# A change to a kernel

A Trainium2 kernel in raw Bass. Each change is traced through the code before it is run; then its result is given, and at the end why.

## The inputs

From the reference program:

~~~python
kernel_name = 'mk_gnn_resnorm_d2_gnn_r8_8c7efd'
~~~

The reference program's inputs, by name, type and shape:

~~~text
x: float32 [6250, 160]
src: int32 [200000]
dst: int32 [200000]
edge_attr_4: float32 [200000, 4]
edge_attr_8: float32 [200000, 8]
node_vec1: float32 [6250, 1]
L0_gnn_W_sc_s: float32 [64, 64]
L0_gnn_W_sc_v: float32 [32, 32]
L0_gnn_W1_s: float32 [64, 64]
L0_gnn_W1_v: float32 [32, 32]
L0_gnn_W2_s: float32 [96, 64]
L0_gnn_W2_v: float32 [96, 32]
L0_gnn_W3: float32 [96, 1]
L0_gnn_fcW1: float32 [8, 64]
L0_gnn_fcW2: float32 [64, 192]
L1_gnn_W1: float32 [64, 64]
L1_gnn_W2: float32 [32, 64]
L1_gnn_W3: float32 [64, 32]
L1_gnn_W4: float32 [32, 32]
L1_gnn_W5: float32 [32, 32]
L1_gnn_Ws: float32 [64, 64]
L1_gnn_Wv: float32 [32, 32]
~~~

## The kernel

This version passes the check below. Parts that the changes do not touch are left out, as marked.

~~~python
from contextlib import ExitStack
import numpy as np
import concourse.bass as bass
from concourse import mybir
ALU = mybir.AluOpType
ACT = mybir.ActivationFunctionType
F32 = mybir.dt.float32
I32 = mybir.dt.int32
BF16 = mybir.dt.bfloat16
AX = mybir.AxisListType
P = 128
NODES, EDGES = 6250, 200000
MUL0, MUL1 = 64, 32
D = MUL0 + 3 * MUL1
NY = 4
RAD, HID = 8, 64
WNUM = 2 * MUL0 + 2 * MUL1
CH = 7
CHUNK = CH * P
NCH = -(-EDGES // CHUNK)
RING = 4
assert NCH % RING == 0
TILES = NCH * CH
EPAD = TILES * P
WIN = P // NY
FRONT = (CH + 1) // 2
SPAN = FRONT * P
G = 7
NT = -(-NODES // P)
NG = NT // G
PAIRS = [(a, b) for b in range(3) for a in range(3)]
TERMS = len(PAIRS) - 1
K_HALF = TERMS * RAD
assert 2 * K_HALF <= P
STEP_EDGES = RING * CHUNK
SUB = RAD * STEP_EDGES // P
XT_RING = 3
assert NG * G == NT and NG % XT_RING == 1
LOOPS = NCH // RING
ROW = NY * D
BLOCKS = ROW // P
PIECE = 512
TOTAL_ROWS = (LOOPS - 1) * PIECE
BATCH = 5
EARLY, LATE = 2, (LOOPS - 1) // BATCH - 2
EARLY_NODES = EARLY * BATCH * PIECE // NY
assert TOTAL_ROWS >= (NODES + WIN) * NY
PROD = 2 * D
OUTS = (1 + D, D)
INV3, INV6 = 1 / np.sqrt(3.0), 1 / np.sqrt(6.0)
MIX = 1 / np.sqrt(MUL0 + MUL1)
C1 = np.sqrt(3.0 / (MUL0 + 2 * MUL1))
LIN_S, LIN_V = 1 / np.sqrt(MUL0), 1 / np.sqrt(MUL1)
NEIGHBORS = 10.0
EPS = 1e-5
TURN = 2 * np.pi
TURN_HI = 6.28125
TURN_MID = float(np.float32(TURN - TURN_HI))
TURN_LO = float(TURN - TURN_HI - TURN_MID)
ROUND = 1.5 * 2.0**23
PI_IN = 3.1415925
def split_in_three(nc, dve, value, rest, parts):
    nc.vector.tensor_copy(parts[:, 0, :], value)
    dve.drain()
    nc.vector.tensor_tensor(rest, value, parts[:, 0, :], ALU.subtract)
    dve.drain()
    nc.vector.tensor_copy(parts[:, 1, :], rest)
    dve.drain()
    nc.vector.tensor_tensor(rest, rest, parts[:, 1, :], ALU.subtract)
    dve.drain()
    return nc.vector.tensor_copy(parts[:, 2, :], rest)
def store_parts(eng, keep, i, b, parts, stored):
    eng.dma_start(keep["radial_parts"].rearrange("(l a p j) -> l p a j", a=3, p=P, j=SUB)[
        bass.ds(i * 3 + b, 1)].rearrange("l p a j -> (l p) a j"), parts).then_inc(stored, 16)
def load_and_embed(nc, io, keep):
    with ExitStack() as ctx:
        def sb(name, shape, dt=F32):
            return ctx.enter_context(nc.sbuf_tensor(name, shape, dt))
        def sem(name):
            return ctx.enter_context(nc.semaphore(name))
        xt_a = sb("xt_a", [P, XT_RING, G * P])
        xt_b = sb("xt_b", [MUL1, XT_RING, G * P])
        embed_a = sb("embed_a", [P, 2, P])
        embed_b = sb("embed_b", [MUL1, 2, MUL1])
# ... lines 85 to 95 left out
        range_rows = sb("range_rows", [NCH // 2, 2, 2], I32)
        least = sb("least", [P, 2, 2 * LOOPS])
        banks = ctx.enter_context(nc.psum_tensor("embed_banks", [P, G, 512], F32))
        embed_in = sem("embed_in")
# ... lines 100 to 123 left out
        def _(sp):
            def load_columns(g):
                h, cols = g % XT_RING, slice(g * (G * P), (g + 1) * (G * P))
                sp.dma_start(xt_a[:, h, :], io["x_t"][0:P, cols]).then_inc(xt_in[h], 16)
                sp.dma_start(xt_b[:, h, :], io["x_t"][P:D, cols]).then_inc(xt_in[h], 16)
            def clear(k):
                rows = keep["total0"][k * (BATCH * PIECE):(k + 1) * (BATCH * PIECE), :]
                sp.dma_start(rows.rearrange("(k p r) f -> p k (r f)", p=P, r=PIECE // P),
                             keep["zeros"][:].unsqueeze(1).broadcast_to([P, BATCH, PIECE // P * D])
                             ).then_inc(keep["early_zeros"], 16)
            sp.dma_start(embed_a[:], io["embed_a"]).then_inc(embed_in, 16)
# ... lines 135 to 141 left out
            for i in range(2):
                sp.dma_start(raw[:, i * SUB:(i + 1) * SUB], io["radial"][i]).then_inc(raw_in, 16)
            for g in range(XT_RING, NG):
                sp.wait_ge(embedded, (g - XT_RING + 1) * G)
                load_columns(g)
# ... lines 147 to 150 left out
            sp.wait_ge(zeros_made, 1)
            clear(0)
            sp.wait_ge(rows_stored, 16 * NG)
            for k in range(1, EARLY):
                clear(k)
            sp.dma_start(keep["y"][:, TILES // 2:, :], io["y"][:, TILES // 2:, :]).then_inc(keep["y_in"], 16)
            sp.wait_ge(parts_stored, 32 * 3)
        @block.tensor
        def _(pe):
            pe.wait_ge(embed_scaled, 2)
            def embed_group(g, i, h):
                pe.wait_ge(xt_in[h], i * 32 + 32)
                for t in range(G):
                    pe.wait_ge(self_out, g * G + (t + 1))
                    out = banks[:, t, 0:2 * D].rearrange("p (a f) -> p a f", a=2)
                    cols = slice(t * P, t * P + P)
                    pe.matmul(out[:, :, 0:P], xt_a[:, h, cols], embed_a[:], start=True, stop=True)
                    pe.matmul(out[:, :, P:], xt_b[:, h, cols], embed_b[:], start=True, stop=True).then_inc(embedded, 1)
            with pe.Fori(0, NG // XT_RING) as i:
                for h in range(XT_RING):
                    embed_group(i * XT_RING + h, i, h)
            embed_group(NG - 1, NG // XT_RING, 0)
        @block.scalar
        def _(act):
            act.wait_ge(zeros_made, 1)
            nc.scalar.activation(warm[:], keep["zeros"][:, 0:1], ACT.Copy)
            act.wait_ge(attr_in, 16)
            with act.Fori(0, NG) as g:
                for t in range(G):
                    n = g * G + t
# ... lines 181 to 185 left out
                act.dma_start(keep["src_table"].rearrange("(t p) f -> p t f", p=P)[:, bass.ds(g * G, G), :],
                              keep["rows"][:, bass.ds(g * G, G), :]).then_inc(rows_stored, 16)
            act.wait_ge(rows_stored, 16 * NG)
        @block.vector
        def _(dve):
            nc.vector.memset(keep["zeros"][:], 0.0).then_inc(zeros_made, 1)
            nc.vector.memset(least[:], float(NODES))
            dve.sem_inc(self_out, G)
            dve.wait_ge(embed_in, 32)
            nc.vector.tensor_scalar(embed_a[0:MUL0], embed_a[0:MUL0], float(LIN_S), None, ALU.mult)
            nc.vector.tensor_scalar(embed_a[MUL0:], embed_a[MUL0:], float(LIN_V), None,
                                    ALU.mult).then_inc(embed_scaled, 1)
            nc.vector.tensor_scalar(embed_b[:], embed_b[:], float(LIN_V), None, ALU.mult).then_inc(embed_scaled, 1)
            dve.wait_ge(chunks_in, 16)
            nc.vector.tensor_reduce(range_rows[:, :, 0], dst_chunks[:], AX.X, ALU.min)
            nc.vector.tensor_reduce(range_rows[:, :, 1], dst_chunks[:], AX.X, ALU.max).then_inc(ranges_made, 1)
            dve.wait_ge(attr_in, 16)
            def take_self(groups):
                with dve.Fori(*groups) as g:
                    for t in range(G):
                        n = g * G + t
                        dve.wait_ge(rows_out, n + 1)
                        nc.vector.tensor_scalar(keep["sc"][:, bass.ds(n, 1), :].rearrange("p t f -> p (t f)"),
                                                banks[:, t, D:2 * D], keep["attr"][:, bass.ds(n, 1)], None,
                                                ALU.mult).then_inc(self_out, 1)
            take_self((0, 2))
# ... lines 212 to 216 left out
            dve.drain()
            nc.vector.tensor_reduce(least[:, 0, 0:LOOPS], keep["first_node"][:].rearrange("p (l r) -> p l r", r=RING),
                                    AX.X, ALU.min)
            reach, at = 1, 0
            while reach < LOOPS:
                dve.drain()
                nc.vector.tensor_tensor(least[:, 1 - at, 0:LOOPS], least[:, at, 0:LOOPS],
                                        least[:, at, reach:reach + LOOPS], ALU.min)
                reach, at = 2 * reach, 1 - at
            for first, then in ((1 / P, -(P - 1) / (2 * P)), (1.0, ROUND), (1.0, -ROUND)):
                dve.drain()
                nc.vector.tensor_scalar(least[:, at, 0:LOOPS], least[:, at, 0:LOOPS], first, then, ALU.mult, ALU.add)
            dve.drain()
            nc.vector.tensor_copy(keep["ready"][:], least[:, at, 0:LOOPS])
            take_self((3, 4))
            dve.wait_ge(dst_in, 16)
            nc.vector.tensor_copy(keep["dst"][:], dst_int[:])
            take_self((4, 5))
            dve.wait_ge(weights_in, 16 * len(weights))
            nc.vector.tensor_scalar(keep["fc2"][:], keep["fc2"][:], float(1 / np.sqrt(HID)), None, ALU.mult)
            split_in_three(nc, dve, fc1_rows[:], fc1_rest[:], fc1_parts)
            dve.drain()
            nc.vector.tensor_scalar(fc1_rows[:], fc1_parts[:, 0, :], fc1_masks[:, 0:1], None, ALU.mult)
            dve.drain()
            nc.vector.scalar_tensor_tensor(fc1_rows[:], fc1_parts[:, 1, :], fc1_masks[:, 1:2], fc1_rows[:],
# ... lines 242 to 247 left out
            dve.drain()
            nc.vector.tensor_scalar(keep["map0"][:, :, 0:1], keep["map0"][:, :, 0:1], 0.1, None, ALU.mult)
            take_self((5, NG))
        @block.gpsimd
        def _(pool):
# ... lines 253 to 266 left out
def sum_over_edges(nc, io, keep, layer, result=None):
    weighted = layer == 0
    table = keep["src_table"] if weighted else keep["x1_table"]
    total = keep["total0"] if weighted else keep["total1"]
    width = PROD if weighted else D
    with ExitStack() as ctx:
        def sb(name, shape, dt=F32):
            return ctx.enter_context(nc.sbuf_tensor(f"{name}{layer}", shape, dt))
        def sem(name):
            return ctx.enter_context(nc.semaphore(f"{name}{layer}"))
        def psum(name, shape):
            return ctx.enter_context(nc.psum_tensor(f"{name}{layer}", shape, F32))
# ... lines 279 to 291 left out
        turn_bank = psum("turn_bank", [P, 512])
        map_bank = psum("map_bank", [P, 512])
        if weighted:
            product = sb("product", [P, 2, CH, PROD])
            radial = sb("radial", [2 * K_HALF, 2, SPAN], BF16)
            raw = sb("raw", [P, SUB])
            rest = sb("rest", [P, SUB])
            parts = sb("parts", [P, 3, SUB], BF16)
            hidden = sb("hidden", [2 * HID, SPAN])
            hid_bank = psum("hid_bank", [2 * HID, 512])
            w_banks = psum("w_banks", [P, 4, 512])
        rows_in = [sem(f"rows_in_slot{q}_") for q in range(RING)]
        indices_ready = sem("indices_ready")
        gathers_begun = sem("gathers_begun")
        radial_in = [sem("radial_in_even"), sem("radial_in_odd")]
        hid_ready = sem("hid_ready")
        hid_active = sem("hid_active")
        w_ready = sem("w_ready")
        w_used = sem("w_used")
        chunk_summed = sem("chunk_summed")
        spread_ready = sem("spread_ready")
        more_spread = sem("more_spread")
        window_ready = sem("window_ready")
        window_added = sem("window_added")
        slab_in = sem("slab_in")
        slab_stored = sem("slab_stored")
        all_stored = sem("all_stored")
        late_rows_seen = sem("late_rows_seen")
        totals_complete = sem("totals_complete")
        sums_in = sem("sums_in")
        transposed = sem("transposed")
        turned_out = sem("turned_out")
        mapped = sem("mapped")
        results_out = sem("results_out")
        relus_used = sem("relus_used")
        var_ready = sem("var_ready")
        std_ready = sem("std_ready")
        normed = sem("normed")
        result_stored = sem("result_stored")
        zeros_in_loop = sem("zeros_in_loop")
        next_zeros = sem("next_zeros")
        x_in = sem("x_in")
        raw_in = sem("raw_in")
        split = sem("split")
        parts_stored = sem("parts_stored")
        block = ctx.enter_context(nc.Block())
        node_map = keep["map0"] if weighted else keep["map1"]
        outs = OUTS[layer]
        results = map_bank[:, P:P + outs]
        banks_of = [[0, 1], [4, 5], [6], [2, 3]]
        NB = len(banks_of)
        def node_counter(eng, name):
            counter = eng.alloc_register(f"{name}{layer}")
            eng.reg_mov(counter, 0)
            return counter
        def tile_of(eng, counter):
            return eng.snap(counter, min_val=0, max_val=NT - 1)
        def if_ready(eng, i, counter, work):
            ready = eng.value_load(keep["ready"][0:1, bass.ds(i, 1)])
            tile = tile_of(eng, counter)
            with eng.If(ready > tile):
                work(tile)
                eng.reg_add(counter, counter, 1)
        def if_begun(eng, begun, counter, work):
            first, tile = eng.snap(begun), tile_of(eng, counter)
            with eng.If(first > tile):
                work(tile)
                eng.reg_add(counter, counter, 1)
        def over_rest(eng, counter, *works):
            with eng.Fori(tile_of(eng, counter), NT) as tile:
                for work in works:
                    work(tile)
        def over_chunks(eng, step):
            with eng.Fori(0, NCH // RING - 1) as i:
                for h in range(RING):
                    step(i * RING + h, i, h)
            for h in range(RING):
                step(NCH - RING + h, NCH // RING - 1, h)
        def is_last(c, ahead):
            return isinstance(c, int) and c + ahead >= NCH
        def lap(i, h, ring):
            return i * (RING // ring) + (h // ring + 1)
        def bounds(eng, c, addressed=False):
            known = dict(min_val=0, max_val=NODES - 1) if addressed else {}
            lo = eng.value_load(keep["ranges"][0:1, bass.ds(c * 2, 1)], **known)
            hi = eng.value_load(keep["ranges"][0:1, bass.ds(c * 2 + 1, 1)], **known)
            return lo, hi
        def stage_indices(copy, c, h):
            copy(indices[:, h, :], keep["src"][:, bass.ds(c * CH, CH)]).then_inc(indices_ready, 1)
        @block.gpsimd
        def _(pool):
            def gather(c, h):
                pool.wait_ge(indices_ready, c + 1)
                pool.sem_inc(gathers_begun, 1)
                for k in range(CH):
                    pool.indirect_dma_start(
                        gathered[:, h, k, :], None, table,
                        bass.IndirectOffsetOnAxis(indices[:, h, k:k + 1], axis=0),
                    ).then_inc(rows_in[h], 16)
            for c in range(RING):
                gather(c, c)
            def gather_ahead(c, i, h):
                if is_last(c, RING):
                    return
                if weighted:
                    pool.wait_ge(w_used, (c + 1) * NB)
                else:
                    pool.wait_ge(chunk_summed, c + 1)
                gather(c + RING, h)
            over_chunks(pool, gather_ahead)
        @block.sync
        def _(sp):
            passes = sp.alloc_register(f"sp_passes{layer}")
            sp.reg_mov(passes, 0)
            if weighted:
                sp.wait_ge(keep["early_zeros"], 16 * EARLY)
            sp.dma_start(slab[:], total[0:P, :]).then_inc(slab_stored, 16)
            begun = node_counter(sp, "sp_begun")
            def load_node(tile):
                n = sp.snap(passes)
                sp.wait_ge(slab_stored, n * 16 + 16)
                sp.sem_inc(totals_complete, 1)
                sp.wait_ge(transposed, tile + 1)
                sp.dma_start(sums[:], total[0:NT * P * NY, :].rearrange("(t p d) f -> t p (d f)", p=P, d=NY)[
                    bass.ds(tile, 1)].rearrange("t p f -> p (t f)")).then_inc(sums_in, 16)
            def add_windows(c, early=False):
                lo, hi = bounds(sp, c, addressed=True)
                if early:
                    with sp.If(hi >= EARLY_NODES - WIN):
                        sp.wait_ge(zeros_in_loop, 16 * BATCH * LATE)
                        sp.sem_inc(late_rows_seen, 1)
                with sp.Fori(lo, hi + 1, WIN) as base:
                    n = sp.snap(passes)
                    rows = total[bass.ds(base * NY, P), :]
                    sp.wait_ge(slab_stored, n * 16 + 16)
                    sp.dma_start(slab[:], rows).then_inc(slab_in, 16)
                    sp.wait_ge(window_added, n + 2)
                    sp.dma_start(rows, slab[:]).then_inc(slab_stored, 16)
                    sp.reg_add(passes, passes, 1)
            def loop_step(i, early=False):
                if_ready(sp, i, begun, load_node)
                for h in range(RING):
                    add_windows(i * RING + h, early)
            if weighted:
                with sp.Fori(0, LATE) as i:
                    loop_step(i, early=True)
                sp.wait_ge(zeros_in_loop, 16 * BATCH * LATE)
            with sp.Fori(LATE if weighted else 0, LOOPS) as i:
                loop_step(i)
            over_rest(sp, begun, load_node)
            n = sp.snap(passes)
            sp.wait_ge(slab_stored, n * 16 + 16)
            sp.sem_inc(all_stored, 1)
        @block.tensor
        def _(pe):
            def make_hidden(c, i, h):
                pe.wait_ge(radial_in[h % 2], lap(i, h, 2) * 16)
                if not (isinstance(c, int) and c == 0):
                    pe.wait_ge(hid_active, c)
                pe.matmul(hid_bank[:, 0:SPAN], keep["fc1"][:], radial[:, h % 2, :],
                          start=True, stop=True).then_inc(hid_ready, 1)
            def make_weights(c):
                pe.wait_ge(hid_active, c + 1)
                for banks, tiles in (((0, 1), (0, 4, 1, 5)), ((2, 3), (6, 2, 3))):
                    if not (isinstance(c, int) and c == 0):
                        pe.wait_ge(w_used, (c - 1) * NB + (banks[1] + 1))
                    for k in tiles:
                        b = next(b for b in banks if k in banks_of[b])
                        j = banks_of[b].index(k)
                        part = slice(0, HID) if k < FRONT else slice(HID, 2 * HID)
                        at = k % FRONT * P
                        mm = pe.matmul(w_banks[:, b, j * WNUM:(j + 1) * WNUM], hidden[part, at:at + P],
                                       keep["fc2"][part, :], start=True, stop=True)
                        if k == banks_of[b][-1]:
                            mm.then_inc(w_ready, 1)
            passes = pe.alloc_register(f"pe_passes{layer}")
            extra = pe.alloc_register(f"pe_extra{layer}")
            pe.reg_mov(passes, 0)
            pe.reg_mov(extra, 0)
            def sum_window(h, n, made, count):
                pe.wait_ge(window_added, n + 1)
                pe.wait_ge(made, count + 1)
                for k in range(CH):
                    mm = pe.matmul(window[:, 0:width], spread[:, h % 2, k, :],
                                   product[:, h % 2, k, :] if weighted else gathered[:, h, k, :],
                                   start=(k == 0), stop=(k == CH - 1))
                mm.then_inc(window_ready, 1)
                pe.reg_add(passes, passes, 1)
            def sum_windows(c, i, h):
                if not weighted:
                    pe.wait_ge(rows_in[h], lap(i, h, RING) * (16 * CH))
                sum_window(h, pe.snap(passes), spread_ready, c)
                lo, hi = bounds(pe, c)
                with pe.If(hi - lo >= WIN):
                    with pe.Fori(lo + WIN, hi + 1, WIN):
                        sum_window(h, pe.snap(passes), more_spread, pe.snap(extra))
                        pe.reg_add(extra, extra, 1)
            def turn_node(tile):
                pe.wait_ge(sums_in, tile * 16 + 16)
                pe.wait_ge(results_out, tile + 1)
                for k in range(BLOCKS):
                    out = turn_bank[:, k * P:(k + 1) * P] if k < BLOCKS - 1 else map_bank[:, 0:P]
                    mm = pe.transpose(out, sums[:, k * P:(k + 1) * P], keep["identity"][:])
                mm.then_inc(transposed, 1)
            def map_node(tile):
                pe.wait_ge(turned_out, tile + 1)
                for k in range(BLOCKS):
                    mm = pe.matmul(results, turned[:, k * P:(k + 1) * P], node_map[:, k, :],
                                   start=(k == 0), stop=(k == BLOCKS - 1))
                mm.then_inc(mapped, 1)
            begun, done = node_counter(pe, "pe_begun"), node_counter(pe, "pe_done")
            pe.sem_inc(transposed, 1)
            if weighted:
                make_hidden(0, 0, 0)
                make_weights(0)
                make_hidden(1, 0, 1)
            def step(c, i, h):
                if weighted and not is_last(c, 1):
                    make_weights(c + 1)
                if weighted and not is_last(c, 2):
                    make_hidden(c + 2, i, h + 2)
                sum_windows(c, i, h)
                if h == 1:
                    if_ready(pe, i, begun, turn_node)
                if h == 2:
                    if_begun(pe, begun, done, map_node)
# ... lines 518 to 520 left out
        def _(act):
            def turn_out(tile):
                act.wait_ge(transposed, tile + 2)
                nc.scalar.copy(turned[:, 0:512], turn_bank[:])
                nc.scalar.copy(turned[:, 512:], map_bank[:, 0:P]).then_inc(turned_out, 1)
            def take_results(tile):
                act.wait_ge(mapped, tile + 1)
                if weighted:
                    nc.scalar.copy(keep["rows"][:, bass.ds(tile, 1), :].rearrange("p t f -> p (t f)"), results[:, 1:])
                    nc.scalar.copy(keep["angle"][:, bass.ds(tile, 1)], results[:, 0:1]).then_inc(results_out, 1)
                else:
                    act.wait_ge(relus_used, tile + 1)
                    nc.scalar.activation(relus[:], results, ACT.Relu).then_inc(results_out, 1)
            begun, done = node_counter(act, "act_begun"), node_counter(act, "act_done")
            act.sem_inc(results_out, 1)
            if not weighted:
                closed = node_counter(act, "act_closed")
                def close_node(tile):
                    act.wait_ge(var_ready, tile + 1)
                    nc.scalar.activation(norm[:, 1:2], norm[:, 0:1], ACT.Sqrt).then_inc(std_ready, 1)
                    act.wait_ge(normed, tile + 1)
                    act.dma_start(result.rearrange("(t p) f -> p t f", p=P)[:, bass.ds(tile, 1), :],
                                  keep["rows"][:, bass.ds(tile, 1), :]).then_inc(result_stored, 16)
                for c in range(RING):
                    stage_indices(nc.scalar.copy, c, c)
                def stage_ahead(c, i, h):
                    if not is_last(c, RING):
                        act.wait_ge(rows_in[h], lap(i, h, RING) * (16 * CH))
                        stage_indices(nc.scalar.copy, c + RING, h)
                    if h == 1:
                        if_ready(act, i, begun, turn_out)
                    if h == 2:
                        if_begun(act, begun, done, take_results)
                    if h == 3:
                        if_begun(act, begun, closed, close_node)
                over_chunks(act, stage_ahead)
                over_rest(act, begun, turn_out, take_results, close_node)
                act.wait_ge(result_stored, 16 * NT)
                return
            def load_radial(i, h):
                i, h = i + h // RING, h % RING
                if h == 0 and not isinstance(i, int):
                    act.wait_ge(parts_stored, i * 48)
                at = i * (len(PAIRS) * RAD * STEP_EDGES) + h * CHUNK
                rows = keep["radial_parts"][bass.ds(at, K_HALF * STEP_EDGES)].rearrange("(k e) -> k e", e=STEP_EDGES)
                act.dma_start(radial[:, h % 2, :],
                              rows[:, 0:2 * SPAN].rearrange("k (b e) -> b k e", b=2)).then_inc(radial_in[h % 2], 16)
            load_radial(0, 0)
            load_radial(0, 1)
            def activate(c, i, h):
                if not (isinstance(c, int) and c == 0):
                    act.wait_ge(w_ready, c * NB)
                act.wait_ge(hid_ready, c + 1)
                nc.scalar.activation(hidden[:], hid_bank[:, 0:SPAN], ACT.Silu,
                                     scale=float(1 / np.sqrt(RAD))).then_inc(hid_active, 1)
                if not is_last(c, 2):
                    load_radial(i, h + 2)
            def clear(table, at):
                return act.dma_start(table[bass.ds(at, PIECE), :].rearrange("(p r) f -> p (r f)", p=P),
                                     keep["zeros"][:])
            def loop_step(i, late=False, group=None):
                if group is not None:
                    act.dma_start(keep["x"][:, bass.ds(group * G, G), :],
                                  io["x"][:, bass.ds(group * G, G), :]).then_inc(x_in, 16)
                act.dma_start(raw[:], io["radial"].rearrange("l p j -> p l j")[:, bass.ds(i + 2, 1), :].rearrange(
                    "p l j -> p (l j)")).then_inc(raw_in, 16)
                for h in range(1, RING + 1):
                    activate(i * RING + h, i, h)
                    if h == 2:
                        clear(keep["total1"], i * PIECE).then_inc(next_zeros, 16)
                    if late:
                        for k in (0, 1) if h == 1 else (h,):
                            clear(total, (i * BATCH + (EARLY * BATCH + k)) * PIECE).then_inc(zeros_in_loop, 16)
                    if h == 2:
                        act.wait_ge(split, i + 1)
                    if h >= 2:
                        store_parts(act, keep, i + 2, h - 2, parts[:], parts_stored)
                    if h == 3:
                        if_ready(act, i, begun, turn_out)
                    if h == 4:
                        if_begun(act, begun, done, take_results)
            activate(0, 0, 0)
            with act.Fori(0, LATE) as i:
                loop_step(i, late=True)
            with act.Fori(LATE, LATE + NG) as i:
                loop_step(i, group=i - LATE)
            with act.Fori(LATE + NG, LOOPS - 1) as i:
                loop_step(i)
            act.wait_ge(parts_stored, 48 * LOOPS)
            for h in range(1, RING):
                activate(NCH - RING + h, LOOPS - 1, h)
            if_ready(act, LOOPS - 1, begun, turn_out)
            if_begun(act, begun, done, take_results)
            over_rest(act, begun, turn_out, take_results)
            act.wait_ge(next_zeros, 16 * (LOOPS - 1))
            act.wait_ge(x_in, 16 * NG)
        @block.vector
        def _(dve):
            passes = dve.alloc_register(f"dve_passes{layer}")
            dve.reg_mov(passes, 0)
            def weigh(c, i, h):
                slot, half = h % RING, h % 2
                dve.wait_ge(rows_in[slot], lap(i, h, RING) * (16 * CH))
                if not is_last(c, RING):
                    stage_indices(nc.vector.tensor_copy, c + RING, slot)
                for b, tiles in enumerate(banks_of):
                    m, pair = len(tiles), slice(tiles[0], tiles[-1] + 1)
                    dve.wait_ge(w_ready, c * NB + b + 1)
                    w = w_banks[:, b, 0:m * WNUM].rearrange("p (t w) -> p t w", t=m)
                    nc.vector.tensor_tensor(
                        product[:, half, pair, :].rearrange("p t (a f) -> p t a f", a=2)[:, :, :, 0:MUL0],
                        w[:, :, 0:2 * MUL0].rearrange("p t (a f) -> p t a f", a=2),
                        gathered[:, slot, pair, 0:MUL0].unsqueeze(2).broadcast_to([P, m, 2, MUL0]), ALU.mult)
                    for j, k in enumerate(tiles):
                        last = nc.vector.tensor_tensor(
                            product[:, half, k, :].rearrange("p (a f) -> p a f", a=2)[:, :, MUL0:D].rearrange(
                                "p a (c u) -> p a c u", c=3),
                            w[:, j, 2 * MUL0:].rearrange("p (a u) -> p a u", a=2).unsqueeze(2).broadcast_to(
                                [P, 2, 3, MUL1]),
                            gathered[:, slot, k, MUL0:D].rearrange("p (c u) -> p c u", c=3).unsqueeze(1).broadcast_to(
                                [P, 2, 3, MUL1]), ALU.mult)
                    last.then_inc(w_used, 1)
            def make_spread(c, h, first, made):
                nc.vector.scalar_tensor_tensor(
                    chosen[:, h % 2, :, :], keep["dst"][:, bass.ds(c * CH, CH)].unsqueeze(2).broadcast_to([P, CH, WIN]), first,
                    keep["window_nodes"][:].unsqueeze(1).broadcast_to([P, CH, WIN]), ALU.subtract, ALU.is_equal)
                dve.drain()
                nc.vector.tensor_tensor(
                    spread[:, h % 2, :, :].rearrange("p k (n d) -> p k n d", d=NY),
                    chosen[:, h % 2, :, :].unsqueeze(3).broadcast_to([P, CH, WIN, NY]),
                    keep["y"][:, bass.ds(c * CH, CH), :].unsqueeze(2).broadcast_to([P, CH, WIN, NY]),
                    ALU.mult).then_inc(made, 1)
            def first_spread(c, h):
                make_spread(c, h, keep["first_node"][:, bass.ds(c, 1)], spread_ready)
            def add_window(n):
                dve.wait_ge(slab_in, n * 16 + 16)
                dve.wait_ge(window_ready, n + 1)
                if not weighted:
                    nc.vector.tensor_tensor(slab[:], window[:, 0:D], slab[:], ALU.add).then_inc(window_added, 1)
                else:
                    nc.vector.scalar_tensor_tensor(slab[:], window[:, 0:D], keep["harmonic_mask"][:, 0:1],
                                                   slab[:], ALU.mult, ALU.add)
                    dve.drain()
                    nc.vector.scalar_tensor_tensor(slab[:], window[:, D:PROD], keep["harmonic_mask"][:, 1:2],
                                                   slab[:], ALU.mult, ALU.add).then_inc(window_added, 1)
                dve.reg_add(passes, passes, 1)
            def sum_windows(c, h):
                lo, hi = bounds(dve, c)
                add_window(dve.snap(passes))
                with dve.If(hi - lo >= WIN):
                    nc.vector.tensor_copy(base[:], keep["first_node"][:, bass.ds(c, 1)])
                    with dve.Fori(lo + WIN, hi + 1, WIN):
                        n = dve.snap(passes)
                        dve.drain()
                        nc.vector.tensor_scalar(base[:], base[:], float(WIN), None, ALU.add)
                        dve.drain()
                        make_spread(c, h, base[:], more_spread)
                        add_window(n)
                dve.sem_inc(chunk_summed, 1)
            if weighted:
                dve.wait_ge(keep["y_in"], 16)
            dve.sem_inc(window_added, 1)
            if weighted:
                dve.sem_inc(parts_stored, 48)
                for c in range(RING):
# ... lines 686 to 688 left out
            def normalise_node(tile):
# ... lines 690 to 696 left out
                dve.drain()
                nc.vector.tensor_scalar(norm[:, 0:1], moments[:, 1:2], EPS, None, ALU.add).then_inc(var_ready, 1)
                dve.wait_ge(std_ready, tile + 1)
                nc.vector.reciprocal(norm[:, 2:3], norm[:, 1:2])
# ... lines 701 to 704 left out
            def step(c, i, h):
                if not is_last(c, 1):
                    if weighted:
                        weigh(c + 1, i, h + 1)
                    first_spread(c + 1, h + 1)
                sum_windows(c, h)
                if weighted and h == 0 and not is_last(c, RING):
                    dve.wait_ge(raw_in, i * 16 + 16)
                    dve.wait_ge(parts_stored, i * 48 + 48)
                    split_in_three(nc, dve, raw[:], rest[:], parts).then_inc(split, 1)
                if not weighted and h == 3:
                    if_ready(dve, i, begun, normalise_node)
            if not weighted:
                begun = node_counter(dve, "dve_begun")
                dve.sem_inc(relus_used, 1)
            over_chunks(dve, step)
            if not weighted:
                over_rest(dve, begun, normalise_node)
def close_layer_0(nc, io, keep):
    with ExitStack() as ctx:
        def sb(name, shape, dt=F32):
            return ctx.enter_context(nc.sbuf_tensor(name, shape, dt))
        def sem(name):
            return ctx.enter_context(nc.semaphore(name))
# ... lines 729 to 745 left out
        mix_banks = ctx.enter_context(nc.psum_tensor("mix_banks", [P, 2, 512], F32))
# ... lines 747 to 757 left out
        def row(place, n):
            return place[:, bass.ds(n, 1), :].rearrange("p t f -> p (t f)")
        def rows_of(place, g):
            return place[:, bass.ds(g * G, G), :].rearrange("p t f -> p (t f)")
        @block.sync
        def _(sp):
            for place, name in ((mid_s, "mid_s"), (mid_v, "mid_v"), (end_s, "end_s"), (end_v, "end_v"),
                                (map1_scale, "map1_scale")):
                sp.dma_start(place[:], io[name]).then_inc(mids_in, 16)
            with sp.Fori(0, NG) as g:
                sp.wait_ge(normed, g + 1)
                sp.dma_start(keep["x1_table"].rearrange("(t p) f -> p t f", p=P)[:, bass.ds(g * G, G), :],
                             keep["rows"][:, bass.ds(g * G, G), :]).then_inc(x1_stored, 16)
            sp.wait_ge(x1_stored, 16 * NG)
        @block.tensor
        def _(pe):
            pe.wait_ge(mids_in, 16 * 5)
            for k in range(BLOCKS):
                cols = slice(k * P, (k + 1) * P)
                pe.matmul(mix_banks[:, 0, k * MUL0:(k + 1) * MUL0], mid_s[:, cols], end_s[:], start=True, stop=True)
                for c in range(3):
                    at = (k * 3 + c) * MUL1
                    mm = pe.matmul(mix_banks[:, 1, at:at + MUL1], mid_v[:, c, cols], end_v[:], start=True, stop=True)
            mm.then_inc(mixed, 1)
        @block.scalar
        def _(act):
            act.wait_ge(angles_ready, 1)
            nc.scalar.activation(sines[:], angles[:], ACT.Sin).then_inc(sines_ready, 1)
            nc.scalar.activation(warm[:], keep["zeros"][:, 0:1], ACT.Sqrt)
            def root(g):
                act.wait_ge(var_ready, g + 1)
                at = bass.ds(g * G, G)
                nc.scalar.activation(norm[:, 1, at], norm[:, 0, at], ACT.Sqrt).then_inc(std_ready, 1)
            def normalise(g):
                act.wait_ge(shift_ready, g + 1)
                for t in range(G):
                    n = g * G + t
                    ins = nc.scalar.activation(row(keep["rows"], n), row(keep["rows"], n), ACT.Identity,
                                               bias=norm[:, 3, bass.ds(n, 1)], scale=norm[:, 2, bass.ds(n, 1)])
                ins.then_inc(normed, 1)
            def weigh_self(g):
                for t in range(G):
                    n = g * G + t
                    ins = nc.scalar.activation(row(keep["sc"], n), row(keep["sc"], n), ACT.Copy,
                                               scale=sines[:, 1, bass.ds(n, 1)])
                ins.then_inc(self_weighted, 1)
            act.wait_ge(sines_ready, 1)
            weigh_self(0)
            with act.Fori(0, NG - 1) as g:
                weigh_self(g + 1)
                root(g)
                normalise(g)
            root(NG - 1)
            normalise(NG - 1)
        @block.vector
        def _(dve):
# ... lines 814 to 817 left out
            dve.drain()
            vv.tensor_scalar(turns[:], turns[:], -ROUND, None, ALU.add)
            for part in (TURN_HI, TURN_MID, TURN_LO):
                dve.drain()
                vv.scalar_tensor_tensor(ang[:], turns[:], -part, ang[:], ALU.mult, ALU.add)
            dve.drain()
            vv.tensor_scalar(below[:], ang[:], float(np.pi / 2), float(-TURN), ALU.is_gt, ALU.mult)
            vv.tensor_scalar(angles[:, 1, :], ang[:], float(np.pi / 2), None, ALU.add)
            vv.tensor_scalar(angles[:, 0, :], ang[:], PI_IN, -PI_IN, ALU.min, ALU.max)
            dve.drain()
# ... lines 828 to 834 left out
            def add(g):
                for t in range(G):
                    n = g * G + t
                    vv.scalar_tensor_tensor(row(keep["rows"], n), row(keep["rows"], n), sine_attr[:, bass.ds(n, 1)],
                                            row(x, n), ALU.mult, ALU.add)
                dve.drain()
                dve.wait_ge(self_weighted, g + 1)
                vv.tensor_tensor(rows_of(keep["rows"], g), rows_of(keep["rows"], g), rows_of(keep["sc"], g), ALU.add)
                dve.drain()
            def take_stats(g):
                for t in range(G):
                    vv.bn_stats(stats6[:, t, :], row(keep["rows"], g * G + t))
                dve.drain()
                for t in range(G):
                    vv.bn_aggr(stats2[:, t, :], stats6[:, t, :])
                dve.drain()
                at = bass.ds(g * G, G)
                vv.tensor_copy(stats[:, at, :], stats2[:])
                vv.tensor_scalar(norm[:, 0, at], stats2[:, :, 1], EPS, None, ALU.add).then_inc(var_ready, 1)
            def make_shift(g):
                at = bass.ds(g * G, G)
                dve.wait_ge(std_ready, g + 1)
                vv.reciprocal(norm[:, 2, at], norm[:, 1, at])
                dve.drain()
                vv.scalar_tensor_tensor(norm[:, 3, at], stats[:, at, 0], -1.0, norm[:, 2, at],
                                        ALU.mult, ALU.mult).then_inc(shift_ready, 1)
            add(0)
            take_stats(0)
            with dve.Fori(0, NG - 1) as g:
                add(g + 1)
                make_shift(g)
# ... lines 866 to 870 left out
            vv.tensor_tensor(keep["map1"][:, :, MUL0:].rearrange("p k (c u) -> p k c u", c=3),
                             mix_banks[:, 1, 0:BLOCKS * 3 * MUL1].rearrange("p (k c u) -> p k c u", k=BLOCKS, c=3),
                             map1_scale[:, :, 1:].unsqueeze(3).broadcast_to([P, BLOCKS, 3, MUL1]), ALU.mult)
            make_shift(NG - 1)
def build(nc, io, out):
    with ExitStack() as ctx:
        def sb(name, shape, dt=F32):
            return ctx.enter_context(nc.sbuf_tensor(name, shape, dt))
        keep = {
# ... lines 880 to 888 left out
            "first_node": sb("first_node", [P, NCH]),
            "ready": sb("ready", [P, LOOPS], I32),
            "fc1": sb("fc1", [2 * K_HALF, 2 * HID], BF16),
            "fc2": sb("fc2", [2 * HID, WNUM]),
# ... lines 893 to 897 left out
            "zeros": sb("zeros", [P, PIECE // P * D]),
            "y_in": ctx.enter_context(nc.semaphore("y_in")),
            "early_zeros": ctx.enter_context(nc.semaphore("early_zeros")),
            "radial_parts": nc.dram_tensor("radial_parts", ((LOOPS + 1) * len(PAIRS) * P * SUB,), BF16,
                                           kind="Internal").ap(),
            "src_table": nc.dram_tensor("src_table", (NT * P, D), F32, kind="Internal").ap(),
            "x1_table": nc.dram_tensor("x1_table", (NT * P, D), F32, kind="Internal").ap(),
            "total0": nc.dram_tensor("total0", (TOTAL_ROWS, D), F32, kind="Internal").ap(),
            "total1": nc.dram_tensor("total1", (TOTAL_ROWS, D), F32, kind="Internal").ap(),
            "range_table": nc.dram_tensor("range_table", (1, 2 * NCH), I32, kind="Internal").ap(),
# ... lines 908 to 912 left out
def kernel(**inputs):
# ... lines 914 to 917 left out
    def by_node(a):
        full = np.zeros((NT * P, a.shape[1]), a.dtype)
        full[:NODES] = a
        return np.ascontiguousarray(full.reshape(NT, P, -1).transpose(1, 0, 2))
    def by_edge(a, fill=0):
        full = np.full((EPAD, a.shape[1]), fill, a.dtype)
        full[:EDGES] = a
        return full
    def in_tiles(a):
        return np.ascontiguousarray(a.reshape(TILES, P, -1).transpose(1, 0, 2))
    def by_component(a):
        v = a[:, MUL0:].reshape(len(a), MUL1, 3).transpose(0, 2, 1)
        return np.concatenate([a[:, :MUL0], v.reshape(len(a), 3 * MUL1)], axis=1)
    def scalars(d):
        return slice(d * D, d * D + MUL0)
    def vectors(d, c):
        at = d * D + MUL0 + c * MUL1
        return slice(at, at + MUL1)
    def in_blocks(a):
        return np.ascontiguousarray(a.reshape(BLOCKS, P, -1).transpose(1, 0, 2))
# ... lines 938 to 970 left out
    for half in range(2):
        fc1_rows[half, :, half] = np.tile(f["L0_gnn_fcW1"], (TERMS, 1))
# ... lines 973 to 1004 left out
    io = {name: nc.dram_tensor(f"in_{name}", a.shape, mybir.dt.from_np(a.dtype), kind="ExternalInput").ap()
          for name, a in arrays.items()}
    out = nc.dram_tensor("out_rows", (NT * P, D), F32, kind="ExternalOutput").ap()
# ... lines 1008 to 1013 left out
~~~

## The check

Each version is built for the chip and then run in the instruction-level simulator with its race detector on. The run must end, and the outputs must be finite and agree with the reference within bounds. A version can fail by a data race, a semaphore race, a deadlock, NaN or inf, wrong values, a read of memory that it has not written, or a refusal by the build. The simulator fills memory that was never written with NaN and refuses most reads of bytes that still belong to an earlier tile. The race detector takes semaphore waits and drains, with what follows from them, as order. Queue order serves between TensorE's matmuls and transposes, except in the row-tile case below; on another engine it does not order a compute instruction's write after an earlier compute instruction's read, whatever the distance. It also counts as data races, when nothing orders them, two engines on one PSUM bank and 32-partition quadrant, reads included; two matmuls from different row tiles of one tiling mode into one bank and quadrant; and two Pool instructions in which different Q7 cores both read or both write the same 16 partitions, the cores being counted from each operand's start partition. A wait on an engine's compute instruction covers its earlier compute instructions. Most reads of SBUF or PSUM bytes last written under another tensor's name are refused, padding included.

## Change 1, to the kernel above

~~~diff
--- before.py
+++ after.py
@@ -42,7 +42,9 @@
 PIECE = 512
 TOTAL_ROWS = (LOOPS - 1) * PIECE
 BATCH = 5
-EARLY, LATE = 2, (LOOPS - 1) // BATCH - 2
+EARLY = 2
+LATE = TOTAL_ROWS // PIECE - EARLY * BATCH
+LATE_STEPS = -(-LATE // RING)
 EARLY_NODES = EARLY * BATCH * PIECE // NY
 assert TOTAL_ROWS >= (NODES + WIN) * NY
 PROD = 2 * D
@@ -328,7 +330,7 @@
         std_ready = sem("std_ready")
         normed = sem("normed")
         result_stored = sem("result_stored")
-        zeros_in_loop = sem("zeros_in_loop")
+        late_zeros = sem("late_zeros")
         next_zeros = sem("next_zeros")
         x_in = sem("x_in")
         raw_in = sem("raw_in")
@@ -414,11 +416,23 @@
                 sp.wait_ge(transposed, tile + 1)
                 sp.dma_start(sums[:], total[0:NT * P * NY, :].rearrange("(t p d) f -> t p (d f)", p=P, d=NY)[
                     bass.ds(tile, 1)].rearrange("t p f -> p (t f)")).then_inc(sums_in, 16)
+            cleared = sp.alloc_register(f"sp_cleared{layer}")
+            sp.reg_mov(cleared, 0)
+            def clear_next():
+                with sp.If(sp.snap(cleared) < LATE):
+                    piece = sp.snap(cleared, min_val=0, max_val=LATE - 1)
+                    at = (piece + EARLY * BATCH) * PIECE
+                    sp.dma_start(total[bass.ds(at, PIECE), :].rearrange("(p r) f -> p (r f)", p=P),
+                                 keep["zeros"][:]).then_inc(late_zeros, 16)
+                    sp.reg_add(cleared, cleared, 1)
             def add_windows(c, early=False):
                 lo, hi = bounds(sp, c, addressed=True)
                 if early:
+                    clear_next()
                     with sp.If(hi >= EARLY_NODES - WIN):
-                        sp.wait_ge(zeros_in_loop, 16 * BATCH * LATE)
+                        with sp.Fori(0, LATE):
+                            clear_next()
+                        sp.wait_ge(late_zeros, 16 * LATE)
                         sp.sem_inc(late_rows_seen, 1)
                 with sp.Fori(lo, hi + 1, WIN) as base:
                     n = sp.snap(passes)
@@ -433,10 +447,10 @@
                 for h in range(RING):
                     add_windows(i * RING + h, early)
             if weighted:
-                with sp.Fori(0, LATE) as i:
+                with sp.Fori(0, LATE_STEPS) as i:
                     loop_step(i, early=True)
-                sp.wait_ge(zeros_in_loop, 16 * BATCH * LATE)
-            with sp.Fori(LATE if weighted else 0, LOOPS) as i:
+                sp.wait_ge(late_zeros, 16 * LATE)
+            with sp.Fori(LATE_STEPS if weighted else 0, LOOPS) as i:
                 loop_step(i)
             over_rest(sp, begun, load_node)
             n = sp.snap(passes)
@@ -575,10 +589,7 @@
                                      scale=float(1 / np.sqrt(RAD))).then_inc(hid_active, 1)
                 if not is_last(c, 2):
                     load_radial(i, h + 2)
-            def clear(table, at):
-                return act.dma_start(table[bass.ds(at, PIECE), :].rearrange("(p r) f -> p (r f)", p=P),
-                                     keep["zeros"][:])
-            def loop_step(i, late=False, group=None):
+            def loop_step(i, group=None):
                 if group is not None:
                     act.dma_start(keep["x"][:, bass.ds(group * G, G), :],
                                   io["x"][:, bass.ds(group * G, G), :]).then_inc(x_in, 16)
@@ -587,10 +598,8 @@
                 for h in range(1, RING + 1):
                     activate(i * RING + h, i, h)
                     if h == 2:
-                        clear(keep["total1"], i * PIECE).then_inc(next_zeros, 16)
-                    if late:
-                        for k in (0, 1) if h == 1 else (h,):
-                            clear(total, (i * BATCH + (EARLY * BATCH + k)) * PIECE).then_inc(zeros_in_loop, 16)
+                        act.dma_start(keep["total1"][bass.ds(i * PIECE, PIECE), :].rearrange("(p r) f -> p (r f)", p=P),
+                                      keep["zeros"][:]).then_inc(next_zeros, 16)
                     if h == 2:
                         act.wait_ge(split, i + 1)
                     if h >= 2:
@@ -600,11 +609,9 @@
                     if h == 4:
                         if_begun(act, begun, done, take_results)
             activate(0, 0, 0)
-            with act.Fori(0, LATE) as i:
-                loop_step(i, late=True)
-            with act.Fori(LATE, LATE + NG) as i:
-                loop_step(i, group=i - LATE)
-            with act.Fori(LATE + NG, LOOPS - 1) as i:
+            with act.Fori(0, NG) as i:
+                loop_step(i, group=i)
+            with act.Fori(NG, LOOPS - 1) as i:
                 loop_step(i)
             act.wait_ge(parts_stored, 48 * LOOPS)
             for h in range(1, RING):
~~~

### Trace

1. Hunks in order.
- Constants: `LATE` changes from steps to pieces, and `LATE_STEPS` is new.
- Semaphore: `zeros_in_loop` becomes `late_zeros`.
- SP: new register `cleared` and new `clear_next()`, which writes DRAM `total` from `keep["zeros"]`. It is called once per early chunk and up to `LATE` times inside the `hi` branch. Both waits become `16 * LATE`.
- SP loop split: `LATE` becomes `LATE_STEPS`.
- ACT: the helper `clear` goes. The `total1` clear is written inline and the `total0` clears go.
- ACT loops: 0..`NG` with `group=i`, then `NG`..`LOOPS - 1`.

2. Numbers. `CHUNK` = 896, and 200000/896 rounds up to 224, so `NCH` = 224 and `LOOPS` = 56. `TOTAL_ROWS` = 55*512 = 28160. Formerly `LATE` = 55//5 - 2 = 9 steps of 5 pieces, so 45 pieces, numbers 10 to 54. Now `LATE` = 28160//512 - 10 = 45 pieces, and `LATE_STEPS` = ceil(45/4) = 12. The old wait was 16*5*9 = 720 and the new one is 16*45 = 720. `EARLY_NODES` = 2*5*512/4 = 1280, unchanged.

3. Does every late piece get cleared, once? `at = (piece + EARLY * BATCH) * PIECE`. First trip: cleared 0, at 5120, rows 5120 to 5631. Middle: cleared 22, at 16384. Last: cleared 44, at 54*512 = 27648, ending at 28160, the table's end. At cleared 45 the `If` is false, so neither the DMA nor `reg_add` runs. The early loop makes 12*4 = 48 calls, at least 45. Rows 0 to 5119 come from `clear(0)` and `clear(1)` in the first block, each 2560 rows, awaited by `keep["early_zeros"], 16 * EARLY`. The coverage has no gap and no overlap.

4. Can the wait hang? In the `hi` branch at chunk c, c+1 pieces at most are issued. The inner `Fori(0, LATE)` then calls `clear_next` 45 more times, so all 45 are issued before `wait_ge(late_zeros, 720)`. The outer wait after 12 steps follows 48 calls. SP waits only for DMAs already issued, and no engine has to act for them. This cannot stall.

5. Can the wait be met by a different set of increments? Only these 45 DMAs touch `late_zeros`, 16 each, 720 in all. The Trainium skill's DMA page warns that a partial count on a shared semaphore does not say which transfer landed; here the wait asks for the full sum, so each one has landed. Repeat waits in later chunks are already satisfied. `late_rows_seen` is only incremented in the printed lines.

6. Do window accesses overlap clears in flight? A window at `base` touches rows base*4 to base*4+127, with base ≤ hi. Without the branch hi ≤ 1247, so the last row is at most 1247*4+127 = 5115, below 5120. With hi ≥ 1248 the wait precedes the slab load. At about 32 edges per node, node 1248 falls near chunk 44 if the edges are ordered by destination, which is trip 11 of 12. Exactly there the early loop now extends past the old 9 steps, yet the branch still guards each chunk. Chunks from 48 on follow the outer wait.

7. Does `load_node` read uncleared rows? It reads 512 rows at tile*512, so tile 10 or later would need late pieces. It runs at most once per loop step, and early steps now reach i = 11. `ready[i]` is the floor of the smallest remaining first node over 128. It is taken over chunks from 4i on, and `If(ready > tile)` must hold. At i = 11 the remaining edges begin near 11*3584/32 = 1232, so ready is about 9 and the tile read is at most 8, ending at row 4608. Tile 10 would need every remaining node to be at least 1408 by then, with `begun` advanced on nearly each step. With an average of 112 nodes per loop that is not reached. `over_rest` comes after the outer wait.

8. Who wrote `keep["zeros"]`? The DVE memset in `load_and_embed`, under the same name, in the earlier block; SP there already waits for `zeros_made`. Its shape is [128, 512/128*160] = [128, 640], and the destination 512 by 160 viewed as `p (r f)` is 128 by 640. Shapes and F32 dtypes agree, and DRAM to SBUF traffic from SP is a plain DMA. The slowest dimension is 128 on both sides. Only reads of `zeros` occur in this layer's printed code, so ACT and SP reading together is harmless.

9. Registers and values. `cleared` is set by `reg_mov` to 0, and each use takes a fresh `snap`, so no stale value is used after `reg_add`. The bounded snap (0 to 44) lies inside the `If`, where it is true. `lo` and `hi` are loaded before the added instructions and used after; the previous version also used them after an `If`. The new nesting is an `If` in a `Fori` in an `If` in a `Fori`. Eight emitted copies of `clear_next` (four chunks, two sites) add snaps. The Trainium skill does not say how many registers SP has, so a build refusal remains a small residual risk.

10. ACT trips. Old: 9 + 7 + 39 = 55 steps. New: 7 + 48 = 55, i from 0 to 54. `NT` = 49 and `NG` = 7, so groups 0 to 6 load columns 0 to 48, once each, 112 on `x_in`, matching `16 * NG`. The `total1` clears run at every i: 55*16 = 880, matching `16 * (LOOPS - 1)`. No other count on ACT depended on the removed clears, and their only waiter, SP, moved to the new semaphore.

11. `keep["x"]` is now written from step 0 instead of step 9. Its allocation is left out; the printed lines of this layer show no other access to it, and its consumer is in `close_layer_0`, after `act.wait_ge(x_in, 16 * NG)` and the block end. Layer 1 allocates `cleared` but never calls `clear_next`, because `early` stays false there.

12. Weighing: no step left a fault standing. The riskiest new access is a late clear still in flight while SP's slab window moves upward, in steps 9 to 11. It is closed by `with sp.If(hi >= EARLY_NODES - WIN)` followed by the drain loop and `sp.wait_ge(late_zeros, 16 * LATE)`. The forecast is that the version should pass, with the builder's handling of the extra registers as the main doubt.

Verdict before the run: it passes the check (chance of passing: 88 in 100).

### Result

The version passed the check.

## Why change 1 passed

A near version read memory that it had not written, or went out of bounds:

~~~text
OOBError: RegAP byte_offset=18022400 out of bounds for memref total0 with byte size max_offset=18022400
~~~

From that version to this one:

~~~diff
--- before.py
+++ after.py
@@ -420,6 +420,6 @@
             sp.reg_mov(cleared, 0)
             def clear_next():
-                piece = sp.snap(cleared, min_val=0, max_val=LATE - 1)
-                with sp.If(piece < LATE):
+                with sp.If(sp.snap(cleared) < LATE):
+                    piece = sp.snap(cleared, min_val=0, max_val=LATE - 1)
                     at = (piece + EARLY * BATCH) * PIECE
                     sp.dma_start(total[bass.ds(at, PIECE), :].rearrange("(p r) f -> p (r f)", p=P),
~~~

The weak point is the end of the count. `clear_next()` is called 48 times by the early loop, plus 45 more for every chunk that enters the `hi` branch, while only 45 pieces exist. So it is called with `cleared` at 45, and only the `If` keeps that call from issuing a DMA.

The near version's message fits that call exactly. Piece 45 gives row (45 + 10) * 512 = 28160, and at 160 * 4 = 640 bytes a row that is byte 18022400, the size of `total0`.

There the value was snapped with `max_val=LATE - 1` before `with sp.If(piece < LATE)`. That bound asserts 44 at most, which makes the comparison always true. Likely the builder dropped the test on the strength of the bound; the message shows only that the address was used, not how the guard failed.

In the passing version `with sp.If(sp.snap(cleared) < LATE):` tests an unbounded value, and the bounded snap sits inside, where the bound holds. The rule, from the code and the message: a bound claimed for a register must be true where it is claimed.

The windows are ordered after the late clears by `sp.wait_ge(late_zeros, 16 * LATE)`: 720, the full sum of the 45 clears, waited for before any window reaching row 5120 and before the later loop.

On a chip. No chip run of this version is shown, and a pass in the simulator leaves that open.

The trace in hindsight. The forecast was right. Step 3 ("At cleared 45 the `If` is false") and step 9 ("lies inside the `If`, where it is true") decided it; the near version broke on exactly this placement.

Step 6 is false in "trip 11 of 12": chunk 44 gives i = 44 // 4 = 11 counted from 0, the twelfth and last trip. The branch guard it relies on stands regardless. Step 8 has the direction wrong in "DRAM to SBUF traffic": the clear reads `keep["zeros"]` in SBUF and writes `total` in DRAM, as step 1 says; it is a plain DMA either way.

Step 7 rests on an assumed even 32 edges per node, and step 11 partly on left-out lines for the later reader of `keep["x"]`. The pass settles the register doubt of steps 9 and 12 for the build, and shows no race in this run; no run on other inputs is shown.

To carry over. When a counter guards a DMA at the end of a range, check that any `min_val`/`max_val` claimed in a snap already holds where the snap is taken, and that the guard tests a value without that claim.
